# A change to a kernel

A Trainium2 kernel in raw Bass. Each change is traced through the code before it is run; then its result is given, and at the end why.

## The inputs

From the reference program:

~~~python
kernel_name = 'mk_adj_resnorm_d2_adj_r2_a6fed8'
_drawn_inputs = setup_inputs
def setup_inputs(seed: int=0):
    np.random.seed(seed)
    _w = jnp.asarray
    def _rec_inputs():
        import jax
        import jax.numpy as jnp
        _gk = jax.random.key(seed)
        x = -0.0005207 + 1.001 * jax.random.normal(jax.random.fold_in(_gk, 1), (4096, 128), jnp.float32)
        _a = jax.random.bernoulli(jax.random.fold_in(_gk, 2), 0.000976562, (4096, 4096))
        _a = jnp.logical_or(_a, jnp.swapaxes(_a, -1, -2))
        _a = jnp.logical_or(_a, jnp.eye(4096, dtype=bool))
        adj = _a.astype(jnp.int32)
        return (x, adj)
    x, adj = _rec_inputs()
    def _L0_gnn_setup():
        import jax, jax.numpy as jnp
        import numpy as np
        N = 4096
        D_IN = 128
        D_HID = 128
        D_OUT = 128
        key = jax.random.key(seed)
        k_x, k_a, k_q, k_k, k_v = jax.random.split(key, 5)
        X = jax.random.normal(k_x, (N, D_IN), dtype=jnp.float32)
        A = jax.random.randint(k_a, (N, N), 0, 2, dtype=jnp.int32)
        A = A * (1 - jnp.eye(N, dtype=jnp.int32))
        Wq = jax.random.normal(k_q, (D_IN, D_HID), dtype=jnp.float32) / 10.0
        Wk = jax.random.normal(k_k, (D_IN, D_HID), dtype=jnp.float32) / 10.0
        Wv = jax.random.normal(k_v, (D_IN, D_OUT), dtype=jnp.float32) / 10.0
        return {'X': X, 'A': A, 'Wq': Wq, 'Wk': Wk, 'Wv': Wv}
    _L0_gnn_all = _L0_gnn_setup()
    _L0_gnn_in = {k: v for k, v in _L0_gnn_all.items() if k in ('Wq', 'Wk', 'Wv')}
    del _L0_gnn_all
    def _L1_gnn_setup():
        import jax, jax.numpy as jnp
        import numpy as np
        N = 4096
        D_IN = 128
        D_OUT = 128
        NEG_INF = -9000000000000000.0
        key = jax.random.key(seed)
        k1, k2, k3, k4 = jax.random.split(key, 4)
        node_features = jax.random.normal(k1, (N, D_IN), dtype=jnp.float32)
        adjacency_matrix = jax.random.randint(k2, (N, N), 0, 2, dtype=jnp.int32)
        W = jax.random.normal(k3, (D_OUT, D_IN), dtype=jnp.float32) / np.sqrt(D_IN)
        b_W = jnp.zeros((D_OUT,), dtype=jnp.float32)
        a_vec = jax.random.normal(k4, (2 * D_OUT,), dtype=jnp.float32) / np.sqrt(2 * D_OUT)
        b_a = jnp.zeros((1,), dtype=jnp.float32)
        return {'node_features': node_features, 'adjacency_matrix': adjacency_matrix, 'W': W, 'b_W': b_W, 'a_vec': a_vec, 'b_a': b_a}
    _L1_gnn_all = _L1_gnn_setup()
    _L1_gnn_in = {k: v for k, v in _L1_gnn_all.items() if k in ('W', 'b_W', 'a_vec', 'b_a')}
    del _L1_gnn_all
    return {'x': x, 'adj': adj, 'L0_gnn_Wq': _L0_gnn_in['Wq'], 'L0_gnn_Wk': _L0_gnn_in['Wk'], 'L0_gnn_Wv': _L0_gnn_in['Wv'], 'L1_gnn_W': _L1_gnn_in['W'], 'L1_gnn_b_W': _L1_gnn_in['b_W'], 'L1_gnn_a_vec': _L1_gnn_in['a_vec'], 'L1_gnn_b_a': _L1_gnn_in['b_a']}
def setup_inputs(seed=0):
    import zlib
    import numpy as np
    out = dict(_drawn_inputs(seed))
    spreads = {'L1_gnn_b_W': (0.0, 0.1)}
    factors = {}
    for name, (base, spread) in spreads.items():
        noise = np.random.default_rng([zlib.crc32(name.encode()), seed]).standard_normal(out[name].shape)
        drawn = base * np.exp(spread * noise) if base else spread * noise
        out[name] = jnp.asarray(drawn.astype(out[name].dtype))
    for name, factor in factors.items():
        out[name] = (out[name] * factor).astype(out[name].dtype)
    return out
~~~

## The kernel

This version passes the check below. Parts that the changes do not touch are left out, as marked.

~~~python
from contextlib import ExitStack
import numpy as np
import concourse.bass as bass
from concourse import mybir
F32 = mybir.dt.float32
F16 = mybir.dt.float16
F8 = mybir.dt.float8e4
I32 = mybir.dt.int32
ALU = mybir.AluOpType
ACT = mybir.ActivationFunctionType
AX = mybir.AxisListType.X
P = 128
EPS = 1e-5
SLOPE = 0.2
MAX_EXP = 13.5
MAX_F = 1.7
# ... lines 17 to 24 stand in the diff
    T = N // P
    Q = 4
    QUADS = T // Q
    G = 4
    TG = T // G
    GW = TG * P
    HW = GW // 2
    U = 16
    S = G * U
    CW = 1024
    PW = 512
    CHUNKS = N // CW
    PARTS = 4
    LOADS = PARTS * CHUNKS * G
    SLOTS = 8
    NA = 3
# ... lines 41 to 60 stand in the diff
    ba_11 = b_a.rearrange("(a d) -> a d", a=1)
    with ExitStack() as ctx:
        def sb(name, shape, dt=F32):
            return ctx.enter_context(nc.sbuf_tensor(name, shape, dt))
        def sem(name):
            return ctx.enter_context(nc.semaphore(name))
        banks = ctx.enter_context(nc.psum_tensor("banks", [P, 8, 512], F32))
        bank = [banks[:, i, :] for i in range(8)]
        def wide(i):
            return banks[:, i:i + 2, :].rearrange("p b c -> p (b c)")
        def quad(i):
# ... lines 72 to 84 stand in the diff
        wv = sb("wv", [P, D])
        w_nat = sb("w_nat", [P, D])
        acol = sb("acol", [P, 2])
        bcol = sb("bcol", [P, 1])
        brow = sb("brow", [1, D])
        ba = sb("ba", [1, 1])
        u = sb("u", [P, 2])
        bb = sb("bb", [P, 2])
        cs = sb("cs", [P, 2])
# ... lines 94 to 103 left out
        xhat_st = sb("xhat_st", [P, T, D + 2])
        xhat, st_cols = xhat_st[:, :, 0:D], xhat_st[:, :, D:D + 2]
# ... lines 106 to 108 left out
        R = sb("R", [P, 2, GW])
# ... lines 110 to 117 left out
        centre_u = sb("centre_u", [P, D + 2])
        centre = centre_u[:, 0:D]
        m0_t = sb("m0_t", [P, D])
        m0c_um = sb("m0c_um", [P, D + 2])
        w_tc = sb("w_tc", [P, D])
        brow_c = sb("brow_c", [1, D])
# ... lines 124 to 142 stand in the diff
        frstd = sb("frstd", [P, 2, Q])
        diag = sb("diag", [P, T], I32)
        ext = sb("ext", [P, 4])
        checks = sb("checks", [P, T + 4])
        held = sb("held", [P, 1])
# ... lines 148 to 153 stand in the diff
        a_loaded = [sem(f"a_loaded{k}") for k in range(SLOTS)]
        consts_ready = sem("consts_ready")
        vec_const = sem("vec_const")
        pe_const = sem("pe_const")
        norm_ready = sem("norm_ready")
        xt_ready = sem("xt_ready")
        xt_copied = sem("xt_copied")
        y0_ready = sem("y0_ready")
        y0_kept = sem("y0_kept")
        bn_ready = sem("bn_ready")
        moments_ready = sem("moments_ready")
        rv_ready = sem("rv_ready")
        rstd_ready = sem("rstd_ready")
        xhat_ready = sem("xhat_ready")
        xhat_later = sem("xhat_later")
# ... lines 169 to 177 stand in the diff
        at_ready = sem("at_ready")
# ... lines 179 to 191 left out
        out_ready = sem("out_ready")
# ... lines 193 to 201 stand in the diff
            else:
                eng.wait_ge(xhat_later, i - 1)
        def group_at(slot, offset):
            g, rest = divmod(slot - offset, U)
            return g - 1 if rest == 0 and 1 <= g < G else None
        def quad_tiles(i):
            return slice(Q * i, Q * (i + 1))
        with nc.Block() as block:
            @block.sync
            def _(sp):
                def load_x(i):
                    sp.dma_start(x_sb[:, quad_tiles(i), :], x_t[:, i, :, :]).then_inc(x_loaded[i], 16)
                def load(m):
# ... lines 215 to 220 left out
                    sp.dma_start(a_parts[:, m % SLOTS, :, :],
                                 adj_t[:, 2 * g + h, :, col:col + PW]).then_inc(a_loaded[m % SLOTS], 16)
                def store(g, q):
                    if 2 * g + q < 2 * G - 1:
                        sp.wait_ge(out_ready, 2 * g + q + 1)
# ... lines 226 to 247 stand in the diff
                for m in range(SLOTS, LOADS):
# ... lines 249 to 256 left out
            def _(pool):
# ... lines 258 to 264 left out
                nc.gpsimd.affine_select(out=centre, in_=centre, compare_op=ALU.not_equal, fill=1.0 - 1.0 / D,
                                        base=0, pattern=[[-1, P]], channel_multiplier=1).then_inc(consts_ready, 1)
                nc.gpsimd.affine_select(out=last_row[:, :], in_=last_row[:, :], compare_op=ALU.not_equal, fill=-1.0,
                                        base=1 - P, pattern=[[0, P]], channel_multiplier=1).then_inc(consts_ready, 1)
                nc.gpsimd.memset(e_last[0:1, P - 1:P], 1.0).then_inc(consts_ready, 1)
# ... lines 270 to 282 stand in the diff
                    pool.wait_ge(rstd_ready, i + 1)
# ... lines 284 to 289 stand in the diff
                    pool.wait_ge(exps_ready, 3 * i + 1)
# ... lines 291 to 293 left out
                    nc.gpsimd.tensor_tensor(f[:, :, 0:D - 1], xhat[:, ts, 0:D - 1],
# ... lines 295 to 301 left out
                def finish(g, q):
# ... lines 303 to 316 left out
                    nc.gpsimd.tensor_tensor(out_sb[:, quad_tiles(q), :], y[:, quad_tiles(q), :],
                                            frstd[:, q, :].unsqueeze(2).broadcast_to([P, Q, D]),
                                            ALU.mult).then_inc(out_ready, 1)
                root(0)
# ... lines 321 to 330 stand in the diff
            @block.scalar
# ... lines 332 to 337 stand in the diff
                        act.wait_ge(y0_ready, i - 3)
                    nc.scalar.copy(x_tr[:, i % 4, :], ps_xt[i][:, :]).then_inc(xt_copied, 1)
                def keep(i):
                    act.wait_ge(y0_ready, i + 1)
# ... lines 342 to 350 stand in the diff
                                         scale=SLOPE - 1).then_inc(exps_ready, 1)
                    nc.scalar.activation(cr_exp[:, 1, ts], st_cols[:, ts, 0], ACT.Exp, bias=bias[:, 3:4],
                                         scale=1 - SLOPE).then_inc(exps_ready, 1)
                def rows(g, h, src):
# ... lines 355 to 362 stand in the diff
                    act.wait_ge(a_loaded[m % SLOTS], 16 * (m // SLOTS + 1))
                    if n >= 2:
# ... lines 365 to 371 stand in the diff
                        act.wait_ge(fin_mm, 2 * g)
                    nc.scalar.copy(acc_t[:, h * HW:(h + 1) * HW], ps_acc[g % 2][h][:, :]).then_inc(acc_copied, 1)
                def squares(g, q):
# ... lines 375 to 379 left out
                                                   accum_out=ss[:, q, r:r + 1])
# ... lines 381 to 408 stand in the diff
                    if (g := group_at(slot, ACC_AT)) is not None:
# ... lines 410 to 420 left out
                for k in range(2):
                    cols = slice(k * HW // 2, (k + 1) * HW // 2)
# ... lines 423 to 430 left out
                for r in range(2):
                    ins = nc.scalar.activation(out_sb[:, Q + r, :], y[:, Q + r, :], ACT.Copy,
                                               scale=frstd[:, 1, r:r + 1])
                ins.then_inc(out_scaled, 1)
            @block.vector
            def _(dve):
                done = [0]
                def step(ins, s=vec_const):
                    done[0] += 1
                    ins.then_inc(s, 1)
                    dve.wait_ge(s, done[0])
# ... lines 442 to 466 stand in the diff
                                            ALU.mult).then_inc(vec_const, 1)
                    nc.vector.tensor_scalar(bias[:, 1:2], norm_u[:, :], -0.5 * D ** 0.5, float(np.log(V_SCALE)),
                                            ALU.mult, ALU.add).then_inc(vec_const, 1)
                    done[0] += 2
                    step(nc.vector.scalar_tensor_tensor(out=bias[:, 2:3], in0=norm_u[:, :], scalar=D ** 0.5,
                                                        in1=cs[:, 0:1], op0=ALU.mult, op1=ALU.add))
                    nc.vector.tensor_scalar(bias[:, 3:4], bias[:, 2:3], 1 - SLOPE, None,
                                            ALU.mult).then_inc(vec_const, 1)
                    nc.vector.tensor_copy(w2c_den[:, D:D + 1], ident[:, P - 1:P]).then_inc(vec_const, 1)
                    done[0] += 2
                    assert done[0] == BIASES
                def weights2(n):
                    dve.wait_ge(pe_const, 6 + n)
                    if n == 0:
                        step(nc.vector.tensor_copy(w_tc[:, :], ps_w2[:, 0:D]))
                        step(nc.vector.tensor_copy(brow_c[:, :], ps_w2[0:1, D:2 * D]))
                        assert done[0] == ROWS_READY
# ... lines 484 to 540 stand in the diff
                    if b == 0:
                        dve.wait_ge(at_ready, s + 1)
# ... lines 543 to 553 stand in the diff
                    dve.wait_ge(fin_mm, 2 * g + q + 1)
                    nc.vector.reciprocal(rden[:, q, :], ps[:, :, D]).then_inc(rden_ready, 1)
                def residuals(g, q, ps, rs):
# ... lines 557 to 561 left out
                    for r in rs:
                        ins = nc.vector.scalar_tensor_tensor(out=y[:, Q * q + r, :], in0=ps[:, r, 0:D],
# ... lines 564 to 567 left out
                def variances(g, q):
                    n = 2 * g + q
# ... lines 570 to 597 stand in the diff
                                divisors(g, q, quad(2 * (g % 2)))
                            if b == 1 and (g := group_at(slot, at)) is not None:
                                residuals(g, q, quad(2 * (g % 2)), (0, 1))
                            if b == 0 and (g := group_at(slot, at + 1)) is not None:
# ... lines 602 to 644 left out
                nc.vector.tensor_scalar(frv[:, T - Q:T - 2], ss[:, 1, 0:2], 1.0 / D, EPS, ALU.mult,
                                        ALU.add).then_inc(frv_last, 1)
                dve.wait_ge(bn_ready, QUADS + 1)
                nc.vector.scalar_tensor_tensor(out=moments[:, 0, 2:4], in0=bn[:, 2:4, 2], scalar=D * EPS,
                                               in1=bn[:, 2:4, 5], op0=ALU.add, op1=ALU.add).then_inc(moments_ready, 1)
                nc.vector.scalar_tensor_tensor(out=moments[:, 1, 2:4], in0=bn[:, 2:4, 1], scalar=-1.0,
                                               in1=bn[:, 2:4, 4], op0=ALU.mult, op1=ALU.mult).then_inc(moments_ready, 1)
                dve.wait_ge(moments_ready, 2 * QUADS + 2)
                nc.vector.scalar_tensor_tensor(out=frv[:, T - 2:T], in0=moments[:, 0, 2:4], scalar=1.0 / D,
                                               in1=moments[:, 1, 2:4], op0=ALU.mult, op1=ALU.add).then_inc(frv_last, 1)
                dve.wait_ge(frv_last, 2)
                nc.vector.tensor_scalar(checks[:, 0:T], frv[:, :], FLT_MAX, None, ALU.is_le).then_inc(verdict, 1)
# ... lines 657 to 667 left out
                nc.vector.tensor_scalar(flag[:, :], ps_row[0:1, 0:1], total, None, ALU.not_equal).then_inc(verdict, 1)
                dve.wait_ge(verdict, 14)
            @block.tensor
            def _(pe):
# ... lines 672 to 682 stand in the diff
                    ins.then_inc(xt_ready, 1)
                def layer0(i):
                    pe.wait_ge(xt_copied, i + 1)
                    if i == 0:
                        pe.wait_ge(vec_const, M0_READY)
                    elif i == 2:
                        pe.wait_ge(xhat_ready, 1)
                    elif i > 2:
                        pe.wait_ge(y0_kept, i - 2)
                    for q in range(Q):
                        ins = nc.tensor.matmul(ps_y0[i][:, q, 0:D + 2], x_tr[:, i % 4, q * P:(q + 1) * P],
                                               m0c_um[:, :], start=True, stop=True)
# ... lines 695 to 705 stand in the diff
                        ins = nc.tensor.transpose(dst[:, q * P:(q + 1) * P],
# ... lines 707 to 728 stand in the diff
                    else:
                        pe.wait_ge(vec_const, ROWS_READY)
                        nc.tensor.matmul(ps_w2[:, 0:D], less_last[:, :], w_tc[:, :], start=True, stop=False)
                        nc.tensor.matmul(ps_w2[:, 0:D], e_last[:, :], brow_c[:, :], start=False,
                                         stop=True).then_inc(pe_const, 1)
                def turn(s):
# ... lines 735 to 745 stand in the diff
                        ins = nc.tensor.transpose(ps_at[s % NA][:, r * P:(r + 1) * P],
                                                  a16[:, n % 2, r, c // 2, :, c % 2], ident16[:, :])
                    ins.then_inc(at_ready, 1)
                def sums(s):
# ... lines 750 to 756 stand in the diff
                            pe.wait_ge(y_ready, 2 * (g - 1))
# ... lines 758 to 763 left out
                def products(s, b, h):
                    g, t = divmod(s, U)
                    k, j = 2 * s + b, 2 * t + b
                    cols = slice(h * HW, (h + 1) * HW)
# ... lines 768 to 802 left out
                x_turned(0)
                weights()
# ... lines 805 to 840 stand in the diff
                                 stop=True).then_inc(verdict_pe, 1)
# ... lines 842 to 878 left out
        with nc.Block() as block:
            @block.tensor
            def _(pe):
                with if_general(pe):
# ... lines 883 to 897 left out
                    def by_cols(w, bias_row):
                        for i in range(QUADS):
                            for q in range(Q):
                                t = Q * i + q
                                dst = bank[0][:, q * P:(q + 1) * P]
# ... lines 903 to 947 left out
                    def keep(dst):
                        kept[0] += 1
                        act.wait_ge(g_made, kept[0])
                        nc.scalar.copy(dst, bank[0][:, :]).then_inc(g_kept, 1)
# ... lines 952 to 1008 left out
                            def step(ins):
                                done[0] += 1
                                ins.then_inc(g_vec[n], 1)
                                dve.wait_ge(g_vec[n], ROWS[n] * t + done[0])
# ... lines 1013 to 1082 left out
~~~

## The check

Each version is built for the chip and then run in the instruction-level simulator with its race detector on. The run must end, and the outputs must be finite and agree with the reference within bounds. A version can fail by a data race, a semaphore race, a deadlock, NaN or inf, wrong values, a read of memory that it has not written, or a refusal by the build. The simulator fills memory that was never written with NaN and refuses most reads of bytes that still belong to an earlier tile. The race detector takes semaphore waits and drains, with what follows from them, as order. Queue order serves between TensorE's matmuls and transposes, except in the row-tile case below; on another engine it does not order a compute instruction's write after an earlier compute instruction's read, whatever the distance. It also counts as data races, when nothing orders them, two engines on one PSUM bank and 32-partition quadrant, reads included; two matmuls from different row tiles of one tiling mode into one bank and quadrant; and two Pool instructions in which different Q7 cores both read or both write the same 16 partitions, the cores being counted from each operand's start partition. A wait on an engine's compute instruction covers its earlier compute instructions. Most reads of SBUF or PSUM bytes last written under another tensor's name are refused, padding included.

## Change 1, to the kernel above

~~~diff
--- before.py
+++ after.py
@@ -17,8 +17,8 @@
 V_SCALE = 1024.0
 FLT_MAX = float(np.finfo(np.float32).max)
 NEG = 9e15
-ONE = 128.0
-HIGH_BITS = -8192
+CODE_SCALE, CODE_BIAS = 255.0, -254.0
+BELOW = 1 - 2.0 ** -11
 def graph_layers(nc, x, adj, Wq, Wk, Wv, W, b, a_vec, b_a, out, force_general=False):
     N, D = x.shape
     assert D == P and N == 4096
@@ -41,20 +41,18 @@
     NE = 8
     CONV_AHEAD = 6
     HALVED = 3
-    TURN, COPY, MULTIPLY, KEEP = -8, -7, -6, -5
-    STATS, VARY0, EXPS, PACK = -4, -3, -2, -1
+    FIRST = QUADS - 4
     SPREAD_AT, R_AT = (11, 13), (12, 14)
     ACC_AT, PROJECT_AT, FIN_AT, SQUARE_AT, VARY_AT = 4, 5, 8, 10, 12
     NEXT_HALF = 3
-    U_READY, BB_READY, M0_READY, CS_READY, BIASES = 4, 6, 8, 9, 14
+    U_READY, BB_READY, CENTRE_READY, CS_READY, M0_READY, BIASES = 4, 5, 7, 8, 9, 14
     ROWS_READY, W2_READY = 16, 17
     x_t = x.rearrange("(i p q) d -> p i q d", p=P, q=Q)
     out_t = out.rearrange("(i p q) d -> p i q d", p=P, q=Q)
     adj_t = adj.rearrange("(i p q) n -> p i q n", p=P, q=Q)
     x_nat = x.rearrange("(t p) d -> p t d", p=P)
     out_nat = out.rearrange("(t p) d -> p t d", p=P)
-    a1_col = a_vec[0:D].rearrange("(p c) -> p c", c=1)
-    a2_col = a_vec[D:2 * D].rearrange("(p c) -> p c", c=1)
+    a_cols = a_vec.rearrange("(c p) -> p c", p=D)
     b_col = b.rearrange("(p c) -> p c", c=1)
     b_row = b.rearrange("(a d) -> a d", a=1)
     diagonal = adj.rearrange("i j -> (i j)")[0:N * N:N + 1].rearrange("(t p) -> p t", p=P)
@@ -72,13 +70,14 @@
             return banks[:, i:i + 2, :].rearrange("p b (h c) -> p (b h) c", h=2)
         ps_acc = [[bank[0], bank[1]], [bank[2], bank[3]]]
         ps_y0 = [quad(2), quad(0)] + [quad(2)] * (QUADS - 2)
-        ps_xt = [bank[7], bank[4]] * 2 + [bank[7]] * (QUADS - 4)
+        ps_xt = [bank[7], bank[4], bank[6], bank[6]] + [bank[7]] * (QUADS - 4)
         ps_at = [bank[4 + i][:, :].bitcast(F16) for i in range(NA)]
         ps_code = [bank[4 + i][:, :].bitcast(F8).rearrange("p (n b) -> p n b", b=2) for i in range(NA)]
         ps_row = bank[7]
         ps_u = bank[5]
         ps_m0 = bank[6]
-        ps_w2 = bank[6]
+        ps_cs = bank[3]
+        ps_w2 = bank[7]
         ident = sb("ident", [P, P])
         ident16 = sb("ident16", [P, P], F16)
         ones = sb("ones", [P, P])
@@ -124,19 +123,19 @@
         w2c_den = sb("w2c_den", [P, D + 1])
         bn = sb("bn", [P, Q, 6])
         moments = sb("moments", [P, 2, Q])
+        mean_var = sb("mean_var", [P, 2, Q, 2])
         rv = sb("rv", [P, 2, Q])
         rstd = sb("rstd", [P, 2, Q])
         norm_u = sb("norm_u", [P, 1])
         bias = sb("bias", [P, 4])
         minus_half = sb("minus_half", [P, 1])
         half = sb("half", [P, 1])
+        code_bias = sb("code_bias", [P, 1])
         v_exp = sb("v_exp", [P, T])
         cr_exp = sb("cr_exp", [P, 2, T])
-        cr_high = sb("cr_high", [P, 2, T], I32)
         cr_word = sb("cr_word", [P, 2, T])
         cr_half = cr_word[:, :, :].rearrange("p k t -> p (k t)").bitcast(F16).rearrange(
             "p (k t h) -> p k t h", k=2, h=2)
-        c_word = sb("c_word", [P, T])
         rden = sb("rden", [P, 2, Q])
         ss = sb("ss", [P, 2, Q])
         frv = sb("frv", [P, T])
@@ -148,6 +147,7 @@
         w_loaded = sem("w_loaded")
         wv_loaded = sem("wv_loaded")
         avec_loaded = sem("avec_loaded")
+        bcol_loaded = sem("bcol_loaded")
         biases_loaded = sem("biases_loaded")
         diag_loaded = sem("diag_loaded")
         x_loaded = [sem(f"x_loaded{i}") for i in range(QUADS)]
@@ -169,9 +169,9 @@
         exps_ready = sem("exps_ready")
         feat_ready = sem("feat_ready")
         parts_ready = sem("parts_ready")
-        high_ready = sem("high_ready")
+        aggr_ready = sem("aggr_ready")
+        cols_ready = sem("cols_ready")
         words_ready = sem("words_ready")
-        c_ready = sem("c_ready")
         row_ready = sem("row_ready")
         r_ready = sem("r_ready")
         codes_ready = sem("codes_ready")
@@ -193,9 +193,6 @@
         stored = [sem(f"stored{q}") for q in range(2)]
         verdict = sem("verdict")
         verdict_pe = sem("verdict_pe")
-        def quad_at(slot, offset, first=2):
-            i, odd = divmod(slot - offset, 2)
-            return i if not odd and first <= i < QUADS else None
         def wait_xhat(eng, i):
             if i < 2:
                 eng.wait_ge(xhat_ready, i + 1)
@@ -226,22 +223,17 @@
                     else:
                         sp.wait_ge(out_scaled, 2)
                     sp.dma_start(out_t[:, 2 * g + q, :, :], out_sb[:, quad_tiles(q), :]).then_inc(stored[q], 16)
-                sp.dma_start(acol[:, 0:1], a1_col).then_inc(avec_loaded, 16)
-                sp.dma_start(acol[:, 1:2], a2_col).then_inc(avec_loaded, 16)
                 load_x(0)
+                sp.dma_start(acol[:, :], a_cols, allow_slow_non_contiguous=True).then_inc(avec_loaded, 16)
                 load_x(1)
                 load(0)
                 load(1)
-                for dst, src in ((bcol[:, :], b_col), (brow[:, :], b_row), (ba[:, :], ba_11)):
-                    sp.dma_start(dst, src).then_inc(biases_loaded, 16)
                 load_x(2)
                 load_x(3)
                 load(2)
-                load_x(4)
-                load_x(5)
                 load(3)
-                load_x(6)
-                load_x(7)
+                for i in range(4, QUADS):
+                    load_x(i)
                 for m in range(4, SLOTS):
                     load(m)
                 sp.dma_start(diag[:, :], diagonal, allow_slow_non_contiguous=True).then_inc(diag_loaded, 16)
@@ -270,13 +262,18 @@
                 nc.gpsimd.memset(ones[:, :], 1.0).then_inc(consts_ready, 1)
                 nc.gpsimd.memset(minus_half[:, :], -0.5).then_inc(consts_ready, 1)
                 nc.gpsimd.memset(half[:, :], 0.5).then_inc(consts_ready, 1)
+                nc.gpsimd.memset(code_bias[:, :], CODE_BIAS).then_inc(consts_ready, 1)
                 pool.wait_ge(consts_ready, 11)
                 pool.wait_ge(vec_const, CS_READY)
                 nc.gpsimd.tensor_tensor(norm_u[:, :], cs[:, 1:2], half[:, :], ALU.pow).then_inc(norm_ready, 1)
                 def root(i):
-                    pool.wait_ge(rv_ready, i + 1)
                     if i >= 2:
                         wait_xhat(pool, i - 2)
+                        pool.wait_ge(aggr_ready, i - 1)
+                        pool.wait_ge(rstd_ready, i - 1)
+                        nc.gpsimd.tensor_scalar(rv[:, i % 2, :], mean_var[:, i % 2, :, 1], EPS, None,
+                                                ALU.add).then_inc(rv_ready, 1)
+                    pool.wait_ge(rv_ready, i + 1)
                     nc.gpsimd.tensor_tensor(rstd[:, i % 2, :], rv[:, i % 2, :],
                                             minus_half[:, :].broadcast_to([P, Q]), ALU.pow).then_inc(rstd_ready, 1)
                 def divide(i):
@@ -284,6 +281,14 @@
                     nc.gpsimd.tensor_tensor(xhat_st[:, quad_tiles(i), :], xhat_st[:, quad_tiles(i), :],
                                             rstd[:, i % 2, :].unsqueeze(2).broadcast_to([P, Q, D + 2]),
                                             ALU.mult).then_inc(xhat_later, 1)
+                def words(i):
+                    ts = quad_tiles(i)
+                    pool.wait_ge(exps_ready, 3 * i + 3)
+                    nc.gpsimd.tensor_scalar(cr_half[:, :, ts, 1], cr_exp[:, :, ts], BELOW, None,
+                                            ALU.mult).then_inc(words_ready, 1)
+                    pool.wait_ge(words_ready, 2 * i + 1)
+                    nc.gpsimd.tensor_tensor(cr_half[:, :, ts, 0], cr_exp[:, :, ts], cr_half[:, :, ts, 1],
+                                            ALU.subtract).then_inc(words_ready, 1)
                 def features(i):
                     ts = quad_tiles(i)
                     f = feat[:, i % 2, :, :]
@@ -321,10 +326,15 @@
                 root(1)
                 features(0)
                 features(1)
-                for i in range(2, QUADS):
+                for i in (2, 3):
                     root(i)
                     divide(i)
+                for i in range(2, QUADS):
+                    words(i)
                     features(i)
+                    if i + 2 < QUADS:
+                        root(i + 2)
+                        divide(i + 2)
                 for g in range(G):
                     finish(g, 0)
                     finish(g, 1)
@@ -332,6 +342,9 @@
             def _(act):
                 act.dma_start(w_nat[:, :], W).then_inc(w_loaded, 16)
                 act.dma_start(wv[:, :], Wv).then_inc(wv_loaded, 16)
+                act.dma_start(bcol[:, :], b_col).then_inc(bcol_loaded, 16)
+                act.dma_start(ba[:, :], ba_11).then_inc(biases_loaded, 16)
+                act.dma_start(brow[:, :], b_row).then_inc(biases_loaded, 16)
                 def copy_xt(i):
                     act.wait_ge(xt_ready, i + 1)
                     if i >= 4:
@@ -342,9 +355,11 @@
                     nc.scalar.copy(xhat_st[:, quad_tiles(i), :], ps_y0[i][:, :, 0:D + 2]).then_inc(y0_kept, 1)
                 def exps(i):
                     ts = quad_tiles(i)
-                    wait_xhat(act, i)
-                    if i == 0:
+                    if i < 2:
+                        act.wait_ge(cols_ready, i + 1)
                         act.wait_ge(vec_const, BIASES)
+                    else:
+                        wait_xhat(act, i)
                     nc.scalar.activation(v_exp[:, ts], st_cols[:, ts, 1], ACT.Exp, bias=bias[:, 1:2],
                                          scale=1.0).then_inc(exps_ready, 1)
                     nc.scalar.activation(cr_exp[:, 0, ts], st_cols[:, ts, 1], ACT.Exp, bias=bias[:, 0:1],
@@ -355,8 +370,7 @@
                     act.wait_ge(row_ready, 2 * g + h + 1)
                     if g >= 2:
                         act.wait_ge(p_ready, 2 * U * (g - 1))
-                    nc.scalar.activation(R[:, g % 2, h * HW:(h + 1) * HW], src[:, :], ACT.Copy,
-                                         scale=1 / ONE).then_inc(r_ready, 1)
+                    nc.scalar.copy(R[:, g % 2, h * HW:(h + 1) * HW], src[:, :]).then_inc(r_ready, 1)
                 def codes(m):
                     n, part = divmod(m, PARTS)
                     k, h = divmod(part, 2)
@@ -365,7 +379,8 @@
                         act.wait_ge(at_ready, 4 * (n - 2) + 2 * (k + 1))
                     nc.scalar.activation(a8[:, n % 2, Q * h:Q * (h + 1), k * PW:(k + 1) * PW],
                                          a_parts[:, m % SLOTS, :, :],
-                                         ACT.Relu, scale=ONE, saturate=False).then_inc(codes_ready, 1)
+                                         ACT.Relu, bias=code_bias[:, :], scale=CODE_SCALE,
+                                         saturate=False).then_inc(codes_ready, 1)
                 def copy_acc(g, h):
                     act.wait_ge(mm_done, 2 * U * (g + 1))
                     if g >= 1:
@@ -381,28 +396,30 @@
                     ins.then_inc(ss_ready, 1)
                 copy_xt(0)
                 copy_xt(1)
+                act.wait_ge(consts_ready, 12)
                 codes(0)
                 codes(1)
                 exps(0)
+                copy_xt(2)
                 exps(1)
-                copy_xt(2)
+                rows(0, 0, ps_row)
+                rows(0, 1, ps_row)
                 copy_xt(3)
-                rows(0, 0, ps_acc[0][0])
-                rows(0, 1, ps_acc[0][1])
                 keep(2)
                 codes(2)
-                keep(3)
                 codes(3)
                 for slot in range(-2, S):
-                    if (i := quad_at(slot, COPY, 4)) is not None:
-                        copy_xt(i)
-                    if (i := quad_at(slot, KEEP, 4)) is not None:
+                    i = slot + 5
+                    if 3 <= i < QUADS:
                         keep(i)
-                    if (i := quad_at(slot, EXPS)) is not None:
+                    if 4 <= i + 1 < QUADS:
+                        copy_xt(i + 1)
+                    m = slot + CONV_AHEAD
+                    if m < LOADS:
+                        codes(m)
+                    i = slot + 4
+                    if 2 <= i < QUADS:
                         exps(i)
-                    m = slot + CONV_AHEAD
-                    if 4 <= m < LOADS:
-                        codes(m)
                     for h in range(2):
                         if slot % U == R_AT[h] and slot >= 0 and slot // U + 1 < G:
                             rows(slot // U + 1, h, ps_row)
@@ -442,25 +459,30 @@
                 dve.wait_ge(consts_ready, 11)
                 step(nc.vector.tensor_tensor(less_last[:, :], ident[:, :], last_row[:, :], ALU.add))
                 step(nc.vector.tensor_copy(ident16[:, :], ident[:, :]))
+                dve.wait_ge(avec_loaded, 16)
+                dve.wait_ge(bcol_loaded, 16)
+                nc.vector.scalar_tensor_tensor(out=bb[:, 0:1], in0=acol[:, 0:1], scalar=acol[:, 1:2], in1=bcol[:, :],
+                                               op0=ALU.add, op1=ALU.mult).then_inc(vec_const, 1)
+                done[0] += 1
                 dve.wait_ge(pe_const, 1)
                 step(nc.vector.tensor_copy(u[:, :], ps_u[:, 0:2]))
+                assert done[0] == U_READY
+                nc.vector.tensor_tensor(bb[:, 1:2], u[:, 1:2], u[:, 1:2], ALU.mult).then_inc(vec_const, 1)
+                done[0] += 1
+                assert done[0] == BB_READY
                 dve.wait_ge(pe_const, 2)
-                step(nc.vector.tensor_tensor(m0_t[:, :], ps_m0[:, 0:D], ident[:, :], ALU.add))
-                assert done[0] == U_READY
-                dve.wait_ge(biases_loaded, 16 * 3)
-                nc.vector.scalar_tensor_tensor(out=bb[:, 0:1], in0=acol[:, 0:1], scalar=acol[:, 1:2], in1=bcol[:, :],
-                                               op0=ALU.add, op1=ALU.mult).then_inc(vec_const, 1)
-                nc.vector.tensor_tensor(bb[:, 1:2], u[:, 1:2], u[:, 1:2], ALU.mult).then_inc(vec_const, 1)
+                nc.vector.tensor_tensor(m0_t[:, :], ps_m0[:, 0:D], ident[:, :], ALU.add).then_inc(vec_const, 1)
+                dve.wait_ge(pe_const, 3)
+                nc.vector.tensor_copy(centre_u[:, D:D + 2], ps_u[:, 2:4]).then_inc(vec_const, 1)
                 done[0] += 2
-                assert done[0] == BB_READY
-                dve.wait_ge(pe_const, 3)
-                step(nc.vector.tensor_copy(centre_u[:, D:D + 2], ps_u[:, 2:4]))
+                assert done[0] == CENTRE_READY
                 dve.wait_ge(pe_const, 4)
-                step(nc.vector.tensor_copy(m0c_um[:, :], ps_m0[:, 0:D + 2]))
+                nc.vector.tensor_copy(cs[:, :], ps_cs[:, 0:2]).then_inc(vec_const, 1)
+                dve.wait_ge(pe_const, 5)
+                nc.vector.tensor_copy(m0c_um[:, :], ps_m0[:, 0:D + 2]).then_inc(vec_const, 1)
+                done[0] += 2
+                dve.wait_ge(vec_const, done[0])
                 assert done[0] == M0_READY
-                dve.wait_ge(pe_const, 5)
-                step(nc.vector.tensor_copy(cs[:, :], ps_u[:, 0:2]))
-                assert done[0] == CS_READY
                 def biases():
                     dve.wait_ge(norm_ready, 1)
                     nc.vector.tensor_scalar(bias[:, 0:1], norm_u[:, :], (1 - SLOPE) * D ** 0.5, None,
@@ -484,57 +506,56 @@
                     else:
                         step(nc.vector.tensor_copy(w2c_den[:, 0:D], ps_w2[:, 0:D]))
                         assert done[0] == W2_READY
-                def y0(i):
-                    return ps_y0[i][:, :, 0:D + 2] if i < 2 else xhat_st[:, quad_tiles(i), :]
-                def stats(i, n):
+                def stats(i):
+                    dve.wait_ge(y0_ready, i + 1)
+                    if i == 1:
+                        dve.wait_ge(moments_ready, 2)
+                    for r in range(Q):
+                        ins = nc.vector.bn_stats(bn[:, r, :], ps_y0[i][:, r, 0:D])
+                    ins.then_inc(bn_ready, 1)
+                    dve.wait_ge(bn_ready, i + 1)
+                    if i == 1:
+                        dve.wait_ge(rv_ready, 1)
+                    nc.vector.scalar_tensor_tensor(out=moments[:, 0, :], in0=bn[:, :, 2], scalar=D * EPS,
+                                                   in1=bn[:, :, 5], op0=ALU.add, op1=ALU.add).then_inc(moments_ready, 1)
+                    nc.vector.scalar_tensor_tensor(out=moments[:, 1, :], in0=bn[:, :, 1], scalar=-1.0,
+                                                   in1=bn[:, :, 4], op0=ALU.mult, op1=ALU.mult).then_inc(moments_ready, 1)
+                    dve.wait_ge(moments_ready, 2 * i + 2)
+                    nc.vector.scalar_tensor_tensor(out=rv[:, i % 2, :], in0=moments[:, 0, :], scalar=1.0 / D,
+                                                   in1=moments[:, 1, :], op0=ALU.mult,
+                                                   op1=ALU.add).then_inc(rv_ready, 1)
+                def stats_later(i, n):
                     if n == 0:
-                        if i < 2:
-                            dve.wait_ge(y0_ready, i + 1)
-                        else:
-                            dve.wait_ge(y0_kept, i - 1)
-                        if i >= 1:
-                            dve.wait_ge(moments_ready, 2 * i)
+                        dve.wait_ge(y0_kept, i - 1)
+                        dve.wait_ge(moments_ready, 4)
+                        if i > 2:
+                            dve.wait_ge(aggr_ready, i - 2)
                         for r in range(Q):
-                            ins = nc.vector.bn_stats(bn[:, r, :], y0(i)[:, r, 0:D])
+                            ins = nc.vector.bn_stats(bn[:, r, :], xhat[:, Q * i + r, :])
                         ins.then_inc(bn_ready, 1)
-                    elif n == 1:
+                    else:
                         dve.wait_ge(bn_ready, i + 1)
-                        if i >= 1:
-                            dve.wait_ge(rv_ready, i)
-                        nc.vector.scalar_tensor_tensor(out=moments[:, 0, :], in0=bn[:, :, 2], scalar=D * EPS,
-                                                       in1=bn[:, :, 5], op0=ALU.add,
-                                                       op1=ALU.add).then_inc(moments_ready, 1)
-                        nc.vector.scalar_tensor_tensor(out=moments[:, 1, :], in0=bn[:, :, 1], scalar=-1.0,
-                                                       in1=bn[:, :, 4], op0=ALU.mult,
-                                                       op1=ALU.mult).then_inc(moments_ready, 1)
+                        if i >= 4:
+                            dve.wait_ge(rv_ready, i - 1)
+                        for r in range(Q):
+                            ins = nc.vector.bn_aggr(mean_var[:, i % 2, r, :], bn[:, r, :])
+                        ins.then_inc(aggr_ready, 1)
+                def divide(i, cols):
+                    ins = nc.vector.tensor_tensor(xhat_st[:, quad_tiles(i), cols], ps_y0[i][:, :, cols],
+                                                  rstd[:, i % 2, :].unsqueeze(2).broadcast_to(
+                                                      [P, Q, cols.stop - cols.start]), ALU.mult)
+                    if cols.start == D:
+                        ins.then_inc(cols_ready, 1)
                     else:
-                        dve.wait_ge(moments_ready, 2 * i + 2)
-                        if i >= 2:
-                            dve.wait_ge(rstd_ready, i - 1)
-                        nc.vector.scalar_tensor_tensor(out=rv[:, i % 2, :], in0=moments[:, 0, :], scalar=1.0 / D,
-                                                       in1=moments[:, 1, :], op0=ALU.mult,
-                                                       op1=ALU.add).then_inc(rv_ready, 1)
-                def divide(i):
-                    dve.wait_ge(rstd_ready, i + 1)
-                    nc.vector.tensor_tensor(xhat_st[:, quad_tiles(i), :], y0(i),
-                                            rstd[:, i % 2, :].unsqueeze(2).broadcast_to([P, Q, D + 2]),
-                                            ALU.mult).then_inc(xhat_ready, 1)
-                def words(i, n):
+                        ins.then_inc(xhat_ready, 1)
+                def words(i):
                     ts = quad_tiles(i)
-                    if n == 0:
-                        dve.wait_ge(exps_ready, 3 * i + 3)
-                        nc.vector.tensor_scalar(cr_high[:, :, ts], cr_exp[:, :, ts].bitcast(I32), HIGH_BITS, None,
-                                                ALU.bitwise_and).then_inc(high_ready, 1)
-                    elif n == 1:
-                        dve.wait_ge(high_ready, i + 1)
-                        high = cr_high[:, :, ts].bitcast(F32)
-                        nc.vector.tensor_copy(cr_half[:, :, ts, 1], high).then_inc(words_ready, 1)
-                        nc.vector.tensor_tensor(cr_half[:, :, ts, 0], cr_exp[:, :, ts], high,
-                                                ALU.subtract).then_inc(words_ready, 1)
-                    else:
-                        dve.wait_ge(words_ready, 2 * i + 2)
-                        nc.vector.tensor_scalar(c_word[:, ts], cr_word[:, 0, ts], 1 / ONE, None,
-                                                ALU.mult).then_inc(c_ready, 1)
+                    dve.wait_ge(exps_ready, 3 * i + 3)
+                    nc.vector.tensor_scalar(cr_half[:, :, ts, 1], cr_exp[:, :, ts], BELOW, None,
+                                            ALU.mult).then_inc(words_ready, 1)
+                    dve.wait_ge(words_ready, 2 * i + 1)
+                    nc.vector.tensor_tensor(cr_half[:, :, ts, 0], cr_exp[:, :, ts], cr_half[:, :, ts, 1],
+                                            ALU.subtract).then_inc(words_ready, 1)
                 def edges(s, b):
                     g, t = divmod(s, U)
                     k = 2 * s + b
@@ -543,11 +564,11 @@
                         if t == 0:
                             dve.wait_ge(r_ready, 2 * (g + 1))
                         if g == 0 and t % 2 == 0:
-                            dve.wait_ge(c_ready, t // 2 + 1)
+                            dve.wait_ge(words_ready, t + 2)
                     if k >= NE:
                         dve.wait_ge(mm_done, k - NE + 1)
                     nc.vector.scalar_tensor_tensor(out=e_sb[:, k % NE, :], in0=R[:, g % 2, :],
-                                                   scalar=c_word[:, 2 * t + b:2 * t + b + 1],
+                                                   scalar=cr_word[:, 0, 2 * t + b:2 * t + b + 1],
                                                    in1=ps_code[s % NA][:, :, b], op0=ALU.max,
                                                    op1=ALU.mult).then_inc(p_ready, 1)
                 def divisors(g, q, ps):
@@ -570,28 +591,24 @@
                     dve.wait_ge(ss_ready, n + 1)
                     nc.vector.tensor_scalar(frv[:, Q * n:Q * (n + 1)], ss[:, q, :], 1.0 / D, EPS, ALU.mult,
                                             ALU.add).then_inc(frv_ready, 1)
-                for i in range(2):
-                    for n in range(3):
-                        stats(i, n)
-                    if i == 0:
-                        biases()
-                divide(0)
-                divide(1)
-                for i in range(2):
-                    for n in range(3):
-                        words(i, n)
-                weights2(0)
-                weights2(1)
+                scores, inner = slice(D, D + 2), slice(0, D)
+                biases()
+                stats(0)
+                stats(1)
+                dve.wait_ge(rstd_ready, 1)
+                divide(0, scores)
+                divide(0, inner)
+                dve.wait_ge(rstd_ready, 2)
+                divide(1, scores)
+                words(0)
+                words(1)
+                divide(1, inner)
                 for slot in range(S):
                     for b in range(2):
-                        if (i := quad_at(slot, STATS)) is not None:
-                            stats(i, b)
-                        if b == 0 and (i := quad_at(slot, VARY0)) is not None:
-                            stats(i, 2)
-                        if (i := quad_at(slot, PACK)) is not None:
-                            words(i, b)
-                        if b == 0 and (i := quad_at(slot, PACK + 1)) is not None:
-                            words(i, 2)
+                        if 2 <= slot + 1 < QUADS:
+                            stats_later(slot + 1, b)
+                        if b == 0 and slot in (5, 7):
+                            weights2((slot - 5) // 2)
                         for q in range(2):
                             at = FIN_AT + NEXT_HALF * q
                             if b == 0 and (g := group_at(slot, at)) is not None:
@@ -672,11 +689,11 @@
                 pe.wait_ge(consts_ready, 11)
                 def x_turned(i):
                     pe.wait_ge(x_loaded[i], 16)
-                    if i == 2 or i == 3:
-                        pe.wait_ge(xt_copied, i - 1)
+                    if i == 1:
+                        pe.wait_ge(vec_const, CS_READY)
                     elif i == 4:
-                        pe.wait_ge(xt_copied, 3)
-                    elif i > 4:
+                        pe.wait_ge(r_ready, 2)
+                    elif i >= 2:
                         pe.wait_ge(xt_copied, i)
                     for q in range(Q):
                         ins = nc.tensor.transpose(ps_xt[i][:, q * P:(q + 1) * P], x_sb[:, Q * i + q, :], ident[:, :])
@@ -695,11 +712,9 @@
                     ins.then_inc(y0_ready, 1)
                 def spread(g, h, dst):
                     pe.wait_ge(words_ready, 2 * (2 * g + h + 1))
-                    if g == 0:
-                        pe.wait_ge(xhat_ready, 2)
-                    elif g == 1 and h == 0:
-                        pe.wait_ge(xt_copied, QUADS)
-                    else:
+                    if g == 1 and h == 0:
+                        pe.wait_ge(vec_const, W2_READY)
+                    elif g > 0 or h > 0:
                         pe.wait_ge(r_ready, 2 * g + h)
                     for q in range(Q):
                         t = TG * g + Q * h + q
@@ -707,22 +722,24 @@
                                                   cr_word[:, 1, t:t + 1].broadcast_to([P, P]), ident[:, :])
                     ins.then_inc(row_ready, 1)
                 def weights():
-                    pe.wait_ge(avec_loaded, 16 * 2)
+                    pe.wait_ge(avec_loaded, 16)
                     pe.wait_ge(w_loaded, 16)
                     nc.tensor.matmul(ps_u[:, 0:2], w_nat[:, :], acol[:, :], start=True, stop=True).then_inc(pe_const, 1)
                     pe.wait_ge(wv_loaded, 16)
                     nc.tensor.transpose(ps_m0[:, 0:D], wv[:, :], ident[:, :]).then_inc(pe_const, 1)
                     pe.wait_ge(vec_const, U_READY)
                     nc.tensor.matmul(ps_u[:, 2:4], centre, u[:, :], start=True, stop=True).then_inc(pe_const, 1)
-                    pe.wait_ge(vec_const, BB_READY + 1)
+                    pe.wait_ge(vec_const, BB_READY)
+                    pe.wait_ge(biases_loaded, 16 * 2)
+                    nc.tensor.matmul(ps_cs[:, 0:2], ones[:, :], bb[:, :], start=True, stop=False, skip_group_check=True)
+                    nc.tensor.matmul(ps_cs[:, 0:1], ones[0:1, :], ba[:, :], start=False, stop=True,
+                                     skip_group_check=True).then_inc(pe_const, 1)
+                    pe.wait_ge(vec_const, CENTRE_READY)
                     nc.tensor.matmul(ps_m0[:, 0:D + 2], m0_t[:, :], centre_u[:, :], start=True,
                                      stop=True).then_inc(pe_const, 1)
-                    nc.tensor.matmul(ps_u[:, 0:2], ones[:, :], bb[:, :], start=True, stop=False, skip_group_check=True)
-                    nc.tensor.matmul(ps_u[:, 0:1], ones[0:1, :], ba[:, :], start=False, stop=True,
-                                     skip_group_check=True).then_inc(pe_const, 1)
                 def weights2(n):
                     if n == 0:
-                        pe.wait_ge(vec_const, M0_READY)
+                        pe.wait_ge(xt_copied, QUADS)
                         nc.tensor.matmul(ps_w2[:, 0:D], w_nat[:, :], centre, start=True, stop=True)
                         nc.tensor.matmul(ps_w2[0:1, D:2 * D], bcol[:, :], centre, start=True,
                                          stop=True).then_inc(pe_const, 1)
@@ -735,11 +752,8 @@
                     n, c = divmod(s, 4)
                     if c % 2 == 0:
                         pe.wait_ge(codes_ready, PARTS * n + c + 2)
-                    if s == 0:
-                        pe.wait_ge(vec_const, BIASES)
+                    if s == 2:
                         pe.wait_ge(xt_copied, 4)
-                    if s == 2:
-                        pe.wait_ge(vec_const, W2_READY)
                     if s >= NA:
                         pe.wait_ge(p_ready, 2 * (s - NA + 1))
                     for r in range(TG):
@@ -750,7 +764,7 @@
                     g, t = divmod(s, U)
                     if t == 0:
                         if g == 0:
-                            pe.wait_ge(r_ready, 2)
+                            pe.wait_ge(xhat_ready, 2)
                         elif g == 1:
                             pe.wait_ge(y0_kept, QUADS - 2)
                         else:
@@ -805,36 +819,34 @@
                 x_turned(1)
                 layer0(0)
                 layer0(1)
-                weights2(0)
                 x_turned(2)
-                x_turned(3)
-                spread(0, 0, ps_acc[0][0])
-                spread(0, 1, ps_acc[0][1])
-                weights2(1)
-                layer0(2)
                 turn(0)
                 turn(1)
-                layer0(3)
+                spread(0, 0, ps_row)
+                spread(0, 1, ps_row)
+                x_turned(3)
+                layer0(2)
                 for slot in range(S):
-                    if (i := quad_at(slot, TURN, 4)) is not None:
-                        x_turned(i)
-                    if (i := quad_at(slot, MULTIPLY, 4)) is not None:
-                        layer0(i)
+                    if slot == 6 or slot == 8:
+                        weights2((slot - 6) // 2)
                     for h in range(2):
                         if slot % U == SPREAD_AT[h] and slot // U + 1 < G:
                             spread(slot // U + 1, h, ps_row)
                     for q in range(2):
                         if (g := group_at(slot, PROJECT_AT + NEXT_HALF * q)) is not None:
                             project(g, q, quad(2 * (g % 2)))
-                    if 1 < slot < S - NA:
+                    if FIRST < slot < S - NA:
                         turn(slot + NA)
                     if slot < S - HALVED:
                         sums(slot)
-                    if slot == 0:
-                        turn(2)
-                    elif slot == 1:
-                        turn(3)
-                        turn(4)
+                    if slot + 3 < QUADS:
+                        layer0(slot + 3)
+                    if slot + 4 < QUADS:
+                        x_turned(slot + 4)
+                    if slot <= FIRST:
+                        turn(slot + 2)
+                    if slot == FIRST:
+                        turn(slot + 3)
                 last_sums()
                 pe.wait_ge(verdict, 13)
                 nc.tensor.matmul(ps_row[0:1, 0:1], held[:, :], ones[:, 0:1], start=True,
~~~

### Trace

1. Hunks in order.
   - Constants: `ONE`/`HIGH_BITS` become `CODE_SCALE, CODE_BIAS = 255.0, -254.0` and `BELOW`.
   - Slot offsets: replaced by `FIRST = QUADS - 4`; `vec_const` marks renumbered; `a_cols` view.
   - PSUM: `ps_xt` banks 7,4,6,6,7,7,7,7; `ps_cs` = bank 3; `ps_w2` = bank 7.
   - SBUF: `mean_var`, `code_bias` added; `cr_high`, `c_word` gone. Semaphores `bcol_loaded`, `aggr_ready`, `cols_ready` added; `high_ready`, `c_ready` gone.
   - Sync: one `acol` DMA, reordered loads. ACT takes the `bcol`, `ba`, `brow` DMAs.
   - Pool: twelfth `consts_ready`; `root` forms `rv` for i >= 2; new `words`; new loop order.
   - ACT: `exps` waits `cols_ready` for i < 2; plain-copy `rows`; `codes` with a bias; new schedule.
   - DVE: constants reordered; `stats`, `stats_later`, split `divide`, `words`; `edges` reads `cr_word`; `weights2` moves into the slot loop.
   - PE: `x_turned`, `spread`, `weights`, `weights2`, `turn`, `sums` waits changed; new slot schedule.

2. Codes. For adj 0, Relu(-254) = 0; for adj 1, Relu(255 - 254) = 1. The 1/128 factors on R and c go together with the 128, so the scale stays consistent. `code_bias` is a [P,1] pointer operand, written by the Pool memset, and ACT waits `consts_ready, 12` before `codes(0)`. This closes.

3. Does the `vec_const` count still agree? less_last 1, ident16 2, bb0 3, u 4 = `U_READY`; bb1 5 = `BB_READY`; m0_t 6; centre_u 7 = `CENTRE_READY`; cs 8 = `CS_READY`; m0c 9 = `M0_READY`. `biases` adds 2, 1, 2, giving 14; `weights2` gives 16 and 17. All asserts hold. PE's `pe_const` goes u 1, wv 2, centre product 3, cs 4, m0c 5, matching DVE's waits 1 to 5. The first `weights2` increment is therefore 6.

4. Are the start-up banks free?
   - Bank 5's second write waits `U_READY`.
   - Bank 6's m0c write waits `CENTRE_READY`, after DVE's m0_t read.
   - Bank 3 (`ps_cs`) is read before `M0_READY`, which `layer0(0)` awaits before writing banks 2 and 3.
   - `x_turned(3)` waits `xt_copied` 3 before rewriting bank 6; `turn(2)` waits 4.
   - Bank 7 goes from xt 0 to the spreads (separated by `r_ready` 1) to `x_turned(4)`, which waits `r_ready` 2.

   These close. The Trainium skill's PSUM page asks for order per bank and quadrant, and the waits supply it.

5. Semaphores with two producers. `words_ready` 1 to 4 come from DVE, later counts from Pool. Pool's `words(2)` waits `exps_ready, 9`; ACT issues `exps(2)` after `rows(0, 1)`, which needs `row_ready` 2, which needs `words_ready` 4. DVE's counts are thus finished. `rv_ready` 3 comes after `root(1)` waited for 2. No mixed wait here.

6. Who orders Pool's read of `xhat` in `features(0)`? Formerly `exps_ready` implied `xhat_ready`. Now `exps(0)` waits only for `cols_ready` and `BIASES`, while `divide(0, inner)` is later on DVE. The shown wait `pool.wait_ge(exps_ready, 3 * i + 1)` no longer covers it. Lines 291 to 293 are left out and may hold a wait on `xhat_ready`. This stays an open possibility, not a finding.

7. Early pipeline by hand. DVE slot 1 runs `stats_later(2)` with `y0_kept` 1, which `keep(2)` gave. Pool then does `root(2)`, `divide(2)`, and ACT's `exps(2)` in its slot -2 follows. PE slot 0: `sums(0)`, `layer0(3)`, `x_turned(4)`, `turn(2)`; slot 1: `layer0(4)`, `x_turned(5)`, `turn(3)`; slot 2: `turn(4)`; slot 3: `turn(5)`. ACT slot -2's `keep(3)` needs `layer0(3)`, which needs `edges(0)`, which needs `r_ready` 2 and `words_ready` 2, both already given. The same chain carries through `stats_later(5)` in DVE slot 4. It moves.

8. PE slots 4 and 5. QUADS = 8, so FIRST = 4. Slot 4 issues `turn(6)` (wait `p_ready` 8) and `turn(7)` (wait 10). Slot 5 has no `weights2`, since PE's line is `if slot == 6 or slot == 8:`. It enters `if FIRST < slot < S - NA:` and calls `turn(8)`. There `pe.wait_ge(p_ready, 2 * (s - NA + 1))` is 2 * (8 - 3 + 1) = 12. Each `edges` adds one, k = 2s + b, so 12 needs both halves of `edges(5)`.

9. DVE slot 5. The body at b = 0 first runs `stats_later(6, 0)`, then `if b == 0 and slot in (5, 7): weights2((slot - 5) // 2)`. `weights2(0)` begins with `dve.wait_ge(pe_const, 6 + n)`, so 6. The only sixth increment is PE's `weights2(0)`, at the start of PE slot 6.

   Does the placement of `edges` rescue this? Its call is in left-out lines, but everything from `for slot in range(S):` down to `weights2` is printed without a call, and the prologue, printed whole, ends at `divide(1, inner)`. There is no earlier call of `edges(0)`, so a loop over range(S) that covers all S tile pairs calls `edges(slot, b)`, after `weights2`. The old `PACK + 1` placement, which finished quad i's words in slot 2i just before their first use, agrees. When DVE reaches `weights2(0)`, `edges(0)` to `edges(4)` have run and `p_ready` is 10.

10. Is there another way out? PE waits for 12 with 10 given; DVE waits for `pe_const` 6 with 5 given. `p_ready` rises only on DVE's `edges`, and PE cannot reach slot 6 past `turn(8)`. Bank order confirms that the wait is real: `turn(8)` and `edges(5)` share `ps_at[2]`, bank 6. The PE program's order also puts its `weights2(0)` behind `turn(8)`. The cycle is independent of timing.

11. Remaining places. `weights2` on PE waits `xt_copied, QUADS`, so bank 7 is free, and `spread(1, 0)` at slot 11 waits `W2_READY`; both would fit if reached. DVE's second `weights2`, slot 7 against PE slot 8, has the same shape: PE slot 7's `turn(10)` needs `p_ready` 16, that is `edges(7)`, behind DVE's wait for `pe_const` 7.

12. Weighing. The cross-wait between DVE slot 5 and PE slot 5 is certain on every schedule. The `features(0)` read could be reported sooner as a race, but only if the unseen lines lack a wait. The forecast is that the kernel hangs, with DVE at `pe_const` 6 and PE at `p_ready` 12.

Verdict before the run: it deadlocks (chance of passing: 4 in 100).

### Result

The version deadlocked.

~~~text
DeadlockException: Deadlock detected!
simulate(): machine quiescent with 10 timeline(s) still parked — deadlock:
  Core 0: PL waits for DVE, DVE waits for PE, PE waits for ACT, ACT waits for PL.
  The program has branches, so an instruction said to be still to come may never run.
  Core 0: PL is stuck at I-315 (EventSemaphore, just before kernel.py:274): aggr_ready (Sem139) is 4 and must be >= 5. DVE I-914 (BNStatsAggregate, kernel.py:541) would add 1, but comes 8 instructions after I-902, where DVE is stuck; 1 more instruction would add to it.
  Core 0: DVE is stuck at I-902 (TensorCopy, kernel.py:503): pe_const (Sem124) is 5 and must be >= 6. PE I-1641 (Matmult, kernel.py:744) would add 1, but comes 22 instructions after I-1616, where PE is stuck; 1 more instruction would add to it.
  Core 0: PE is stuck at I-1616 (EventSemaphore, just before kernel.py:760): codes_ready (Sem144) is 9 and must be >= 10. ACT I-504 (Activation, kernel.py:380) would add 1, but comes 4 instructions after I-499, where ACT is stuck; 54 more instructions would add to it.
  Core 0: ACT is stuck at I-499 (Activation, kernel.py:363): xhat_later (Sem135) is 4 and must be >= 5. PL I-320 (TensorTensor
~~~

## Trying a fix

Steps 8 and 9 place DVE's `weights2(0)`, at `pe_const` 5 of 6, ahead of PE's. The message, cut after PL I-320, closes another loop: PE's `turn(8)` lacks `codes_ready` 10 from `codes(9)`; ACT's preceding `exps(6)` lacks `xhat_later` 5; Pool's `root(6)` lacks `aggr_ready` 5 from DVE's later `stats_later(6, 1)`. DVE slots 6 and 8 break both loops, keeping PE's schedule.

The same slip follows: `moments_ready` ends at 2 * 2 + 2 = 6, but the tail waits for `2 * QUADS + 2` = 18. `stats_later` must supply two counts per quad; these also replace `aggr_ready` and suit any left-out wait on the old count.

Step 6's read needs `divide(0, inner)`, which `exps_ready` 1 no longer covers, unless left-out lines wait; `wait_xhat` supplies it.

~~~diff
--- before.py
+++ after.py
@@ -170,5 +170,4 @@
         feat_ready = sem("feat_ready")
         parts_ready = sem("parts_ready")
-        aggr_ready = sem("aggr_ready")
         cols_ready = sem("cols_ready")
         words_ready = sem("words_ready")
@@ -270,5 +269,5 @@
                     if i >= 2:
                         wait_xhat(pool, i - 2)
-                        pool.wait_ge(aggr_ready, i - 1)
+                        pool.wait_ge(moments_ready, 2 * i + 2)
                         pool.wait_ge(rstd_ready, i - 1)
                         nc.gpsimd.tensor_scalar(rv[:, i % 2, :], mean_var[:, i % 2, :, 1], EPS, None,
@@ -293,4 +292,5 @@
                     ts = quad_tiles(i)
                     f = feat[:, i % 2, :, :]
+                    wait_xhat(pool, i)
                     pool.wait_ge(exps_ready, 3 * i + 1)
                     wait_xhat(pool, i)
@@ -528,7 +528,5 @@
                     if n == 0:
                         dve.wait_ge(y0_kept, i - 1)
-                        dve.wait_ge(moments_ready, 4)
-                        if i > 2:
-                            dve.wait_ge(aggr_ready, i - 2)
+                        dve.wait_ge(moments_ready, 2 * i)
                         for r in range(Q):
                             ins = nc.vector.bn_stats(bn[:, r, :], xhat[:, Q * i + r, :])
@@ -540,5 +538,6 @@
                         for r in range(Q):
                             ins = nc.vector.bn_aggr(mean_var[:, i % 2, r, :], bn[:, r, :])
-                        ins.then_inc(aggr_ready, 1)
+                            if r >= Q - 2:
+                                ins.then_inc(moments_ready, 1)
                 def divide(i, cols):
                     ins = nc.vector.tensor_tensor(xhat_st[:, quad_tiles(i), cols], ps_y0[i][:, :, cols],
@@ -608,6 +607,6 @@
                         if 2 <= slot + 1 < QUADS:
                             stats_later(slot + 1, b)
-                        if b == 0 and slot in (5, 7):
-                            weights2((slot - 5) // 2)
+                        if b == 0 and slot in (6, 8):
+                            weights2((slot - 6) // 2)
                         for q in range(2):
                             at = FIN_AT + NEXT_HALF * q
~~~

At DVE slot 6, `edges(5)` and `stats_later(6, 1)` are done, so PE can pass `turn(8)` and give `pe_const` 6. At slot 8, `edges(7)` frees `turn(10)` and `pe_const` 7 follows; `W2_READY` still precedes slot 11. `moments_ready` reaches 16 after quad 7 and 18 in the tail. The added `xhat` wait depends on no later Pool work. The main risk is a race, a wrong value or a stale count in left-out code that the deadlock hid; passing is more likely than not. Chance of passing: 76 in 100.

The patched version passed the check.

The pass confirms the patched version as a whole; it was not run on a chip. The slot move cures the reported hang. The two added `moments_ready` counts per quad cure the one at the tail, which is read from the code alone, since the failing run stopped before it. They take the place of `aggr_ready`; lowering the tail's wait to 6 was another place, provided that no left-out line waits for the old counts. The added `wait_xhat` in `features` answered a guess at left-out lines and is surplus for every i: the context of its own hunk shows `wait_xhat(pool, i)` already standing after the `exps_ready` wait. No hunk was tested alone.

## Why change 1 failed

The rule, from code and message: a ring of waits, each increment queued behind the next, never opens. The earlier kernel ran both parts of `weights2` before its slot loops. An absolute wait must not exceed what its producers still add; before, all eight quads fed `moments_ready`. A chip would hang too: the Trainium skill's page on debugging hangs lists unsatisfiable semaphore waits as a cause.

The trace in hindsight. Steps 8 to 10 decided it, by the order of `turn(8)` and the two `weights2(0)`. Step 10 is false in "PE waits for 12 with 10 given", and step 12 in "PE at `p_ready` 12": PE stopped at the earlier wait in `turn(8)`, on `codes_ready`. The `p_ready` cycle lies behind it, and the links through ACT and Pool were missed. Step 11 left out the tail's wait on `moments_ready`. Step 9 inferred the place of `edges` from left-out lines, and step 7's "which needs `edges(0)`" also rested on unprinted lines. Step 6's open question about `features(0)` is settled by a context line of the fix: the wait on `xhat` stood in the left-out lines.

To carry over. When one-off work moves into per-slot loops of two engines, list each wait's slot and the producer's slot and look for a ring through all engines. When a stage stops incrementing a semaphore, recount every later absolute wait on it.
